# A change to a kernel

A Trainium2 kernel in Tile for eight cores. Each change is traced through the code before it is run; then its result is given, and at the end why.

## The inputs

From the reference program:

~~~python
kernel_name = 'mk_macaron_d1_jaxref_r4_582f08'
~~~

The reference program's inputs, by name, type and shape, before any split over the cores:

~~~text
L0_attn_query: bfloat16 [8, 1024, 256]
L0_attn_Wq: bfloat16 [256, 1024]
L0_attn_Wk: bfloat16 [256, 1024]
L0_attn_Wv: bfloat16 [256, 1024]
L0_attn_Wo: bfloat16 [1024, 256]
L0_attn_span_val: bfloat16 [1, 16, 1, 1]
L0_ffn_w_gate: bfloat16 [704, 256]
L0_ffn_w_up: bfloat16 [704, 256]
L0_ffn_w_down: bfloat16 [256, 704]
~~~

## The kernel

This version passes the check below.

~~~python
from concourse import bass, mybir
from concourse.masks import make_identity
DT = mybir.dt
BF, F32, F16, I16, I32 = DT.bfloat16, DT.float32, DT.float16, DT.int16, DT.int32
A = mybir.AluOpType
AF = mybir.ActivationFunctionType
PSUM = bass.MemoryType.PSUM
NT = 8
D = 256
FF = 704
H = 16
ROUND_C = 1.5 * 2.0**32
SUB = 2.0**14
def input_shard_spec():
    allm = ("core_a", "core_b", "hbm")
    return {
        "L0_attn_query": (allm, None, None),
        "L0_ffn_w_down": (allm, None),
    }
class K:
    def __init__(self, tc, ins, outs):
        self.tc, self.nc, self.ins, self.out = tc, tc.nc, ins, outs[0]
    def newton_rstd(self, var, n, eps):
        nc, sm = self.nc, self.small
        v = sm.tile([128, n], F32, name="nv")
        nc.gpsimd.tensor_scalar(out=v[:], in0=var, scalar1=eps, scalar2=None, op0=A.add)
        y = sm.tile([128, n], F32, name="ny")
        nc.gpsimd.tensor_tensor(out=y[:], in0=v[:], in1=self.mhalf[:, 0:n], op=A.pow)
        return y
    def ln_stats(self, src, tiles, need_bias):
        nc, sm = self.nc, self.small
        n = len(tiles)
        st = sm.tile([128, n, 6], F32, name="st")
        mv = sm.tile([128, n, 2], F32, name="mv")
        for i, t in enumerate(tiles):
            nc.vector.bn_stats(out=st[:, i, :], in_=src[:, t, :])
            nc.vector.bn_aggr(out=mv[:, i, :], in_=st[:, i, :])
        rs = self.newton_rstd(mv[:, :, 1], n, 1e-5)
        nb = None
        if need_bias:
            nm = sm.tile([128, n], F32, name="nm")
            nc.gpsimd.tensor_scalar(out=nm[:], in0=mv[:, :, 0], scalar1=-1.0, scalar2=None, op0=A.mult)
            nb = sm.tile([128, n], F32, name="nb")
            nc.gpsimd.tensor_tensor(out=nb[:], in0=nm[:], in1=rs[:], op=A.mult)
        return mv, rs, nb
    def quant(self, src, T, B, floor, tag):
        nc, qp = self.nc, self.qp
        n = 16 * B
        m = qp.tile([128, T, n], BF, name="m_" + tag)
        nc.vector.tensor_scalar(out=m[:].bitcast(I16), in0=src.bitcast(I16), scalar1=0x7FFF, scalar2=None,
                                op0=A.bitwise_and)
        w = 8 * B
        while w >= B:
            nc.vector.tensor_tensor(out=m[:, :, 0:w], in0=m[:, :, 0:w], in1=m[:, :, w : 2 * w], op=A.max)
            w //= 2
        sc = qp.tile([128, T, B], BF, name="sc_" + tag)
        nc.vector.tensor_scalar(out=sc[:], in0=m[:, :, 0:B], scalar1=SUB / 6.0, scalar2=SUB * floor,
                                op0=A.mult, op1=A.max)
        inv = qp.tile([128, T, B], BF, name="inv_" + tag)
        with nc.allow_low_precision("block scale kept in bf16"):
            nc.vector.reciprocal(out=inv[:], in_=sc[:])
        xn = qp.tile([128, T, n], F16, name="xn_" + tag)
        def bc(t):
            return t[:].unsqueeze(2).broadcast_to([128, T, 16, B])
        def v4(t):
            return t.rearrange("p t (j b) -> p t j b", b=B)
        nc.vector.tensor_tensor(out=v4(xn[:]), in0=v4(src), in1=bc(inv), op=A.mult)
        nc.vector.tensor_scalar(out=xn[:].bitcast(I16), in0=xn[:].bitcast(I16), scalar1=ROUND_C, scalar2=ROUND_C,
                                op0=A.add, op1=A.subtract)
        q = qp.tile([128, T, n], BF, name="q_" + tag)
        nc.vector.tensor_tensor(out=v4(q[:]), in0=v4(xn[:]), in1=bc(sc), op=A.mult)
        return q
    def quant_weight(self, src, P, T, out_view, M):
        nc, wp = self.nc, self.wprep
        m = wp.tile([128, T], F32, name="wm")
        nc.vector.tensor_reduce(out=m[0:P, :], in_=src, axis=mybir.AxisListType.X, op=A.max, apply_absolute_value=True)
        sc = wp.tile([128, T], F32, name="wsc")
        nc.vector.tensor_scalar(out=sc[0:P, :], in0=m[0:P, :], scalar1=SUB / 6.0, scalar2=SUB * 1e-12,
                                op0=A.mult, op1=A.max)
        inv = wp.tile([128, T], F32, name="winv")
        nc.vector.reciprocal(out=inv[0:P, :], in_=sc[0:P, :])
        xn = wp.tile([128, T, 16], F16, name="wxn")
        nc.vector.tensor_tensor(out=xn[0:P], in0=src, in1=inv[0:P, :].unsqueeze(2).broadcast_to([P, T, 16]), op=A.mult)
        nc.vector.tensor_scalar(out=xn[0:P].bitcast(I16), in0=xn[0:P].bitcast(I16), scalar1=ROUND_C,
                                scalar2=ROUND_C, op0=A.add, op1=A.subtract)
        nc.vector.tensor_tensor(
            out=out_view, in0=xn[0:P].rearrange("p (m b) j -> p m b j", m=M),
            in1=sc[0:P, :].rearrange("p (m b) -> p m b", m=M).unsqueeze(3).broadcast_to([P, M, T // M, 16]), op=A.mult)
    def wtile(self, shape, dt, name):
        return self.pf.tile(shape, dt, name=name, tag="f")
    def prep_weights(self):
        nc, tc, ins = self.nc, self.tc, self.ins
        pid = nc.sync.partition_id()
        gu = self.wprep.tile([128, 2, D], BF, name="gu")
        for m, key in enumerate(("L0_ffn_w_gate", "L0_ffn_w_up")):
            v = ins[key][:, :].rearrange("(b j) k -> j b k", j=16)
            for j2 in range(2):
                nc.sync.dma_start(out=gu[j2 * 44 : (j2 + 1) * 44, m, :],
                                  in_=v[bass.ds(pid * 2 + j2, 1), :, :].squeeze(0))
        x0 = self.x0
        qv = ins["L0_attn_query"][0].rearrange("(t p) d -> p t d", p=128)
        nc.scalar.dma_start(out=x0[:, 0:2, :], in_=qv[:, 0:2, :])
        wd = self.wprep.tile([32, FF], BF, name="wd")
        nc.scalar.dma_start(out=wd[:], in_=ins["L0_ffn_w_down"][:, :])
        self.span = self.const.tile([128, H], BF, name="span")
        nc.scalar.dma_start(out=self.span[:], in_=ins["L0_attn_span_val"][:, :, 0, 0].broadcast_to([128, H]))
        nc.scalar.dma_start(out=x0[:, 2:8, :], in_=qv[:, 2:8, :])
        guq = self.wprep.tile([128, 2, D], BF, name="guq")
        self.quant_weight(gu[0:88].rearrange("p m (b j) -> p (m b) j", j=16), 88, 32,
                          guq[0:88].rearrange("p m (j b) -> p m b j", j=16), 2)
        send1 = self.wprep.tile([128, 2, 2, 88], BF, name="send1")
        pt = self.wtile([128, 2, 2, 88], BF, "pt1")
        for m in range(2):
            for c in range(2):
                nc.tensor.transpose(pt[:, m, c, :], guq[0:88, m, 128 * c : 128 * c + 128], self.ident[0:88, 0:88])
        nc.vector.tensor_copy(out=send1[:], in_=pt[:])
        yield
        wdq = self.wprep.tile([32, FF], BF, name="wdq")
        self.quant_weight(wd[:].rearrange("p (b j) -> p b j", j=16), 32, 44,
                          wdq[:].rearrange("p (m j b) -> p m b j", j=16, m=1), 1)
        send2 = self.wprep.tile([128, 6, 32], BF, name="send2")
        pt2 = self.wtile([128, 6, 32], BF, "pt2")
        for c in range(6):
            lo = 128 * c if c < 5 else FF - 128
            nc.tensor.transpose(pt2[:, c, :], wdq[:, lo : lo + 128], self.ident[0:32, 0:32])
        nc.vector.tensor_copy(out=send2[:], in_=pt2[:])
        nc.vector.memset(send2[0:64, 5, :], 0.0)
        with tc.collective(replica_groups=[list(range(8))], shared_outs=[self.wgu[:], self.wdn[:]], sems=2) as cc:
            n1 = cc.remote_dma_broadcast_einops(self.wgu[:], send1[:].rearrange("p a b c -> p (a b c)"),
                                                remote_sem=cc.sems[0], repeat="R p f -> S p R f")
            n2 = cc.remote_dma_broadcast_einops(self.wdn[:], send2[:].rearrange("p a b -> p (a b)"),
                                                remote_sem=cc.sems[1], repeat="R p f -> S p R f")
            cc.wait_inc(cc.sems[0], n1, acquire=[self.wgu[:]])
            cc.wait_inc(cc.sems[1], n2, acquire=[self.wdn[:]])
    def load_weights(self):
        nc, ins = self.nc, self.ins
        wgu = self.wgu[:].rearrange("p r (m c n) -> p r m c n", m=2, c=2)
        for c in range(2):
            for m in range(2):
                nc.gpsimd.tensor_copy(out=self.wc[:, c, m, :].rearrange("p (r n) -> p r n", r=8), in_=wgu[:, :, m, c, :])
        for i, key in enumerate(("L0_attn_Wq", "L0_attn_Wk", "L0_attn_Wv")):
            nc.sync.dma_start(out=self.wqkv[:, i, :, :], in_=ins[key][:, :].rearrange("(c p) n -> p c n", p=128))
        nc.scalar.dma_start(out=self.wo[:], in_=ins["L0_attn_Wo"][:, :].rearrange("(c p) n -> p c n", p=128))
    def prep_mask(self):
        nc = self.nc
        span = self.span
        io = self.const.tile([128, NT], F32, name="io")
        nc.gpsimd.iota(io[:], pattern=[[128, NT]], base=0, channel_multiplier=1, allow_small_or_imprecise_dtypes=True)
        sp32 = self.const.tile([128, H], F32, name="sp32")
        nc.gpsimd.tensor_scalar(out=sp32[:], in0=span[:], scalar1=1024.0, scalar2=None, op0=A.mult)
        mk = self.mask
        nc.vector.tensor_tensor(out=mk[:], in0=sp32[:].unsqueeze(1).broadcast_to([128, NT, H]),
                                in1=io[:].unsqueeze(2).broadcast_to([128, NT, H]), op=A.add)
        nc.vector.tensor_scalar(out=mk[:], in0=mk[:], scalar1=1.0 / 33.0, scalar2=0.0, op0=A.mult, op1=A.max)
        nc.vector.tensor_scalar(out=mk[:], in0=mk[:], scalar1=1.0, scalar2=None, op0=A.min)
        nc.vector.tensor_scalar(out=self.vp[:, :, :, 64], in0=mk[:], scalar1=1e-8, scalar2=None, op0=A.add)
    def normalise(self, src, t, out, mv, rs, nb, i, act):
        nc = self.nc
        in0 = src[:, t, :]
        if len(out.shape) == 3:
            in0 = in0.rearrange("p (b j) -> p b j", j=16)
        if act:
            nc.scalar.activation(out=out, in_=in0, func=AF.Identity, scale=rs[:, i : i + 1], bias=nb[:, i : i + 1])
        else:
            nc.vector.tensor_scalar(out=out, in0=in0, scalar1=mv[:, i, 0:1], scalar2=rs[:, i : i + 1],
                                    op0=A.subtract, op1=A.mult)
    def ffn_x(self, src, tiles, act):
        nc = self.nc
        n = len(tiles)
        mv, rs, nb = self.ln_stats(src, tiles, act)
        xh = self.qp.tile([128, 2, D], BF, name="xh")
        for i, t in enumerate(tiles):
            self.normalise(src, t, xh[:, i, :].rearrange("p (j b) -> p b j", j=16), mv, rs, nb, i, act)
        xq = self.quant(xh[:, 0:n, :], n, 16, 1e-12, "x")
        xqT = self.act.tile([128, 2, 2, 128], BF, name="xqT", bufs=4)
        pt = self.pf.tile([128, 2, 2, 128], BF, name="ptx", tag="f")
        for i in range(n):
            for c in range(2):
                nc.tensor.transpose(pt[:, c, i, :], xq[:, i, 128 * c : 128 * c + 128], self.ident[:])
        self.copy(xqT[:, :, 0:n, :], pt[:, :, 0:n, :], act)
        self.xqT[tiles[0]] = xqT
        yield
    def copy(self, out, in_, act):
        if act:
            self.nc.scalar.copy(out=out, in_=in_)
        else:
            self.nc.vector.tensor_copy(out=out, in_=in_)
    def ffn_gu1(self, tiles):
        nc = self.nc
        xqT = self.xqT[tiles[0]]
        wgu = self.wgu[:].rearrange("p r (m c n) -> p r m c n", m=2, c=2)
        hh = self.qp.tile([128, 2, FF], BF, name="hh")
        self.hh[tiles[0]] = hh
        for i in range(2):
            for hf in range(2):
                pw = self.ps.tile([128, 2, 512], F32, name="gpw", tag="s")
                for m in range(2):
                    for c in range(2):
                        nc.tensor.matmul(pw[:, m, 0:352], lhsT=xqT[:, c, i, :],
                                         rhs=wgu[:, 4 * hf : 4 * hf + 4, m, c, :], start=(c == 0), stop=(c == 1))
                s = self.qp.tile([128, 352], BF, name="sg")
                nc.scalar.activation(out=s[:], in_=pw[:, 0, 0:352], func=AF.Silu)
                nc.vector.tensor_tensor(out=hh[:, i, 352 * hf : 352 * hf + 352], in0=s[:], in1=pw[:, 1, 0:352], op=A.mult)
                yield
    def ffn_gu2(self, tiles, wide=False):
        nc = self.nc
        xqT = self.xqT[tiles[0]]
        hh = self.qp.tile([128, 2, FF], BF, name="hh")
        self.hh[tiles[0]] = hh
        for i in range(len(tiles)):
            for k, (lo, w) in enumerate(((0, 256), (256, 256), (512, 192))):
                if wide and k % 2:
                    ps = self.ps.tile([128, 2, 512], F32, name="gpw", tag="s")[:, 0, :]
                else:
                    ps = self.pf.tile([128, 512], F32, name="gps", tag="f")[:]
                ps = ps.rearrange("p (m n) -> p m n", m=2)[:, :, 0:w]
                for c in range(2):
                    nc.tensor.matmul(ps, lhsT=xqT[:, c, i, :], rhs=self.wc[:, c, :, lo : lo + w],
                                     start=(c == 0), stop=(c == 1))
                th = self.qp.tile([128, 352], BF, name="th")
                nc.scalar.activation(out=th[:, 0:w], in_=ps[:, 0, :], func=AF.Tanh, scale=0.5)
                s = self.qp.tile([128, 352], BF, name="sg")
                nc.vector.scalar_tensor_tensor(out=s[:, 0:w], in0=th[:, 0:w], scalar=1.0, in1=ps[:, 0, :],
                                               op0=A.add, op1=A.mult)
                nc.vector.tensor_tensor(out=hh[:, i, lo : lo + w], in0=s[:, 0:w], in1=ps[:, 1, :], op=A.mult)
                yield
    def ffn_dn(self, tiles, finish, floor, split, act):
        nc = self.nc
        hh = self.hh[tiles[0]]
        n = len(tiles)
        wdn = self.wdn[:].rearrange("p r (c n) -> p r c n", c=6)
        if not split:
            hq = self.quant(hh[:, 0:n, :], n, 44, floor, "h")
        for i in range(n):
            if split:
                hqi = self.quant(hh[:, i : i + 1, :], 1, 44, floor, "h")[:, 0, :]
            else:
                hqi = hq[:, i, :]
            pt = self.pf.tile([128, 6, 128], BF, name="pth", tag="f")
            for c in range(6):
                lo = 128 * c if c < 5 else FF - 128
                nc.tensor.transpose(pt[:, c, :], hqi[:, lo : lo + 128], self.ident[:])
            hT = self.act.tile([128, 6, 128], BF, name="hT")
            self.copy(hT[:], pt[:], act)
            dps = self.pf.tile([128, 512], F32, name="dps", tag="f")
            for c in range(6):
                nc.tensor.matmul(dps[:, 0:D], lhsT=hT[:, c, :], rhs=wdn[:, :, c, :], start=(c == 0), stop=(c == 5))
            finish(tiles[i], dps[:, 0:D])
            yield
    def qkv(self, tiles):
        nc = self.nc
        t0 = tiles[0]
        mv, rs, nb = self.ln_stats(self.x1, tiles, True)
        xl = self.qp.tile([128, 2, D], BF, name="xl")
        for i, t in enumerate(tiles):
            self.normalise(self.x1, t, xl[:, i, :], mv, rs, nb, i, True)
        pool, tag = self.po, "o"
        pt = pool.tile([128, 2, 2, 128], BF, name="ptl", tag=tag)
        for i in range(2):
            for c in range(2):
                nc.tensor.transpose(pt[:, c, i, :], xl[:, i, 128 * c : 128 * c + 128], self.ident[:])
        xT = self.act.tile([128, 2, 2, 128], BF, name="xT")
        self.copy(xT[:], pt[:], True)
        yield
        for g in range(4):
            ps = self.ps.tile([128, 2, 2, 256], F32, name="qps", tag="s")
            for k in range(2):
                for m in range(2):
                    for c in range(2):
                        nc.tensor.matmul(ps[:, k, m, :],
                                         lhsT=self.wqkv[:, m, c, 128 * (2 * g + k) : 128 * (2 * g + k) + 128],
                                         rhs=xT[:, c, :, :], start=(c == 0), stop=(c == 1))
            nc.scalar.copy(out=self.qk[:, 2 * g : 2 * g + 2, :, 128 * t0 : 128 * t0 + 256], in_=ps[:])
            i, hf = divmod(g, 2)
            t = tiles[i]
            ps = pool.tile([128, 512], F32, name="vps", tag=tag)
            for c in range(2):
                nc.tensor.matmul(ps[:], lhsT=xT[:, c, i, :], rhs=self.wqkv[:, 2, c, 512 * hf : 512 * hf + 512],
                                 start=(c == 0), stop=(c == 1))
            nc.vector.tensor_tensor(out=self.vp[:, t, 8 * hf : 8 * hf + 8, 0:64],
                                    in0=ps[:].rearrange("p (h d) -> p h d", d=64),
                                    in1=self.mask[:, t, 8 * hf : 8 * hf + 8].unsqueeze(2).broadcast_to([128, 8, 64]),
                                    op=A.mult)
            yield
    def scores(self, tiles, chunks, hp):
        nc = self.nc
        t0, n = tiles[0], len(tiles)
        q0, q1 = 128 * t0, 128 * t0 + 128 * n
        P = self.pp.tile([128, 4, 2, 512], BF, name="P")
        for ci, (w, parts) in enumerate(chunks):
            sp = self.ps.tile([128, 2, 512], F32, name="sps", tag="s")
            for kt, off, lo in parts:
                for a in range(2):
                    r = slice(64 * a, 64 * a + 64)
                    nc.tensor.matmul(sp[:, a, off : off + 128 * n - lo],
                                     lhsT=self.qk[r, hp, 1, 128 * kt : 128 * kt + 128],
                                     rhs=self.qk[r, hp, 0, q0 + lo : q1], start=True, stop=True)
            nc.scalar.activation(out=P[:, ci, :, 0:w], in_=sp[:, :, 0:w], func=AF.Exp, scale=1.0 / 64)
            for kt, off, lo in parts:
                if kt >= t0:
                    dg = P[:, ci, :, off : off + 128]
                    nc.gpsimd.affine_select(out=dg, in_=dg, pattern=[[0, 2], [1, 128]], compare_op=A.is_ge,
                                            fill=0.0, base=0, channel_multiplier=-1)
        return P
    def attn(self, tiles):
        nc = self.nc
        t0, n = tiles[0], len(tiles)
        chunks, parts, off = [], [], 0
        for kt in range(tiles[-1] + 1):
            lo = max(0, 128 * (kt - t0))
            if off + 128 * n - lo > 512:
                chunks.append((off, parts))
                parts, off = [], 0
            parts.append((kt, off, lo))
            off += 128 * n - lo
        chunks.append((off, parts))
        where = {kt: (ci, off, lo) for ci, (_, parts) in enumerate(chunks) for kt, off, lo in parts}
        ot = self.act.tile([128, 8, 2, 128], BF, name="ot")
        Ps = {0: self.scores(tiles, chunks, 0)}
        for hp in range(8):
            if hp < 7:
                Ps[hp + 1] = self.scores(tiles, chunks, hp + 1)
            P = Ps.pop(hp)
            o = self.po.tile([128, 512], F32, name="ops", tag="o")
            for a in range(2):
                for i, t in enumerate(tiles):
                    for kt in range(t + 1):
                        ci, off, lo = where[kt]
                        off += 128 * i - lo
                        nc.tensor.matmul(o[:, 130 * a + 65 * i : 130 * a + 65 * i + 65],
                                         lhsT=P[:, ci, a, off : off + 128],
                                         rhs=self.vp[:, kt, 2 * hp + a, :], start=(kt == 0), stop=(kt == t))
            ov = o[:, 0:260].rearrange("p (a i d) -> p a i d", a=2, i=2)[:, :, 0:n, :]
            rec = self.small.tile([128, 2, 2], F32, name="rec")
            nc.vector.reciprocal(out=rec[:, :, 0:n], in_=ov[:, :, :, 64])
            on = self.qp.tile([128, 2, 2, 64], BF, name="on")
            nc.vector.tensor_tensor(out=on[:, 0:n].rearrange("p i a d -> p a i d"), in0=ov[:, :, :, 0:64],
                                    in1=rec[:, :, 0:n].unsqueeze(3).broadcast_to([128, 2, n, 64]), op=A.mult)
            pt = o[:, 264:392].bitcast(BF).rearrange("p (i q) -> p i q", i=2)
            for i in range(n):
                nc.tensor.transpose(pt[:, i, :], on[:, i, :, :].rearrange("p a d -> p (a d)"), self.ident[:])
            self.copy(ot[:, hp, 0:n, :], pt[:, 0:n, :], False)
            yield
        for i, t in enumerate(tiles):
            ps = self.po.tile([128, 512], F32, name="wops", tag="o")
            for hp in range(8):
                nc.tensor.matmul(ps[:, 0:D], lhsT=ot[:, hp, i, :], rhs=self.wo[:, hp, :], start=(hp == 0), stop=(hp == 7))
            nc.vector.tensor_tensor(out=self.x2[:, t, :], in0=self.x1[:, t, :], in1=ps[:, 0:D], op=A.add)
        yield
    def fin1(self, t, ps):
        self.nc.vector.scalar_tensor_tensor(out=self.x1[:, t, :], in0=ps, scalar=0.5 if t < 4 else 0.25, in1=self.x0[:, t, :],
                                            op0=A.mult, op1=A.add)
    def fin2(self, t, ps):
        self.nc.vector.scalar_tensor_tensor(out=self.xo[:, t, :], in0=ps, scalar=0.25,
                                            in1=self.x2[:, t, :], op0=A.mult, op1=A.add)
    def send(self, tiles):
        nc, tc = self.nc, self.tc
        n = len(tiles)
        every = self.gat.tile([128, 8, n * D], BF, name="every%d" % n)
        with tc.collective(replica_groups=[list(range(8))], shared_outs=[every[:]], sems=1) as cc:
            n1 = cc.remote_dma_broadcast_einops(every[:], self.xo[:, tiles[0] : tiles[0] + n, :].rearrange("p t d -> p (t d)"),
                                                remote_sem=cc.sems[0], repeat="R p f -> S p R f")
            cc.wait_inc(cc.sems[0], n1, acquire=[every[:]])
        for i, t in enumerate(tiles):
            nc.sync.dma_start(out=self.out[:, 128 * t : 128 * t + 128, :].rearrange("r p d -> p r d"),
                              in_=every[:, :, D * i : D * i + D])
    def run(self):
        from contextlib import ExitStack
        tc, nc = self.tc, self.nc
        with ExitStack() as es:
            pool = lambda name, bufs, **k: es.enter_context(tc.tile_pool(name=name, bufs=bufs, **k))
            self.const = pool("const", 1)
            self.wprep = pool("wprep", 1)
            self.small = pool("small", 3)
            self.qp = pool("qp", 2)
            self.act = pool("act", 2)
            self.pp = pool("pp", 3)
            self.ps = pool("ps", 2, space=PSUM)
            self.po = pool("po", 2, space=PSUM)
            self.pf = pool("pf", 2, space=PSUM)
            self.gat = pool("gat", 1)
            c = self.const
            self.ident = c.tile([128, 128], BF, name="ident")
            self.x0 = c.tile([128, NT, D], BF, name="x0")
            self.x1 = c.tile([128, NT, D], F32, name="x1")
            self.x2 = c.tile([128, NT, D], F32, name="x2")
            self.wc = c.tile([128, 2, 2, FF], BF, name="wc")
            self.hh = {}
            self.xo = c.tile([128, NT, D], BF, name="xo")
            self.xqT = {}
            self.wgu = c.tile([128, 8, 352], BF, name="wgu")
            self.wdn = c.tile([128, 8, 192], BF, name="wdn")
            self.wqkv = c.tile([128, 3, 2, 1024], BF, name="wqkv")
            self.wo = c.tile([128, 8, D], BF, name="wo")
            self.mask = c.tile([128, NT, H], F32, name="mask")
            self.vp = c.tile([128, NT, H, 65], BF, name="vp")
            self.qk = c.tile([128, 8, 2, 1024], BF, name="qk")
            make_identity(nc, self.ident[:])
            self.mhalf = c.tile([128, NT], F32, name="mhalf")
            nc.gpsimd.memset(self.mhalf[:], -0.5)
            blocks = [[2 * b, 2 * b + 1] for b in range(4)]
            def drain(*gens):
                for g in gens:
                    for _ in g:
                        pass
            def weave(*gens):
                live = [[g, n, 0] for g, n in gens]
                while live:
                    e = min(live, key=lambda e: e[2] / e[1])
                    e[2] += 1
                    try:
                        next(e[0])
                    except StopIteration:
                        live.remove(e)
            def seq(*gens):
                for g in gens:
                    yield from g
            x1 = lambda b: self.ffn_x(self.x0, blocks[b], True)
            gu1 = lambda b: self.ffn_gu1(blocks[b]) if b < 2 else self.ffn_gu2(blocks[b])
            dn1 = lambda b, split=False: self.ffn_dn(blocks[b], self.fin1, 1e-12 if b < 2 else 2e-12, split, True)
            qkv = lambda b: self.qkv(blocks[b])
            def f2(tiles, last=False):
                yield from self.ffn_x(self.x2, tiles, last)
                yield from self.ffn_gu2(tiles, last)
                yield from self.ffn_dn(tiles, self.fin2, 2e-12, False, last)
                self.send(tiles)
            pw = self.prep_weights()
            next(pw)
            drain(x1(0), pw, x1(1))
            self.load_weights()
            self.prep_mask()
            drain(gu1(0), x1(2), gu1(1), dn1(0, True), x1(3))
            weave((qkv(0), 5), (seq(gu1(2), dn1(1)), 8))
            weave((self.attn([0, 1]), 9), (gu1(3), 6))
            weave((qkv(1), 5), (dn1(2), 2))
            weave((self.attn([2, 3]), 9), (seq(dn1(3), f2([0, 1])), 11))
            drain(qkv(2), qkv(3))
            weave((self.attn([4, 5]), 9), (f2([2, 3]), 9))
            weave((self.attn([6]), 9), (f2([4, 5]), 9))
            weave((self.attn([7]), 9), (f2([6]), 5))
            drain(f2([7], True))
def kernel(tc, ins, outs):
    K(tc, ins, outs).run()
~~~

## The check

Each version is built for the chip and then run in the instruction-level simulator with its race detector on. The run must end, and the outputs must be finite and agree with the reference within bounds. A version can fail by a data race, a semaphore race, a deadlock, NaN or inf, wrong values, a read of memory that it has not written, or a refusal by the build. The simulator fills memory that was never written with NaN and refuses most reads of bytes that still belong to an earlier tile. Tile gives a tile its slot at its first write; tiles of one tag take their slots in the order in which the code first writes them, while other ready work may be reordered; a deadlock over slots is found when the kernel is built.

## Change 1, to the kernel above

~~~diff
--- before.py
+++ after.py
@@ -44,48 +44,65 @@
             nc.gpsimd.tensor_tensor(out=nb[:], in0=nm[:], in1=rs[:], op=A.mult)
         return mv, rs, nb
     def quant(self, src, T, B, floor, tag):
+        q = self.qp.tile([128, T, 16 * B], BF, name="q_" + tag)
+        for _ in self.quant_steps(src, T, B, floor, tag, q[:]):
+            pass
+        return q
+    def quant_steps(self, src, T, B, floor, tag, q):
         nc, qp = self.nc, self.qp
         n = 16 * B
         m = qp.tile([128, T, n], BF, name="m_" + tag)
         nc.vector.tensor_scalar(out=m[:].bitcast(I16), in0=src.bitcast(I16), scalar1=0x7FFF, scalar2=None,
                                 op0=A.bitwise_and)
+        yield
         w = 8 * B
         while w >= B:
             nc.vector.tensor_tensor(out=m[:, :, 0:w], in0=m[:, :, 0:w], in1=m[:, :, w : 2 * w], op=A.max)
             w //= 2
+            yield
         sc = qp.tile([128, T, B], BF, name="sc_" + tag)
         nc.vector.tensor_scalar(out=sc[:], in0=m[:, :, 0:B], scalar1=SUB / 6.0, scalar2=SUB * floor,
                                 op0=A.mult, op1=A.max)
+        yield
         inv = qp.tile([128, T, B], BF, name="inv_" + tag)
         with nc.allow_low_precision("block scale kept in bf16"):
             nc.vector.reciprocal(out=inv[:], in_=sc[:])
+        yield
         xn = qp.tile([128, T, n], F16, name="xn_" + tag)
         def bc(t):
             return t[:].unsqueeze(2).broadcast_to([128, T, 16, B])
         def v4(t):
             return t.rearrange("p t (j b) -> p t j b", b=B)
         nc.vector.tensor_tensor(out=v4(xn[:]), in0=v4(src), in1=bc(inv), op=A.mult)
+        yield
         nc.vector.tensor_scalar(out=xn[:].bitcast(I16), in0=xn[:].bitcast(I16), scalar1=ROUND_C, scalar2=ROUND_C,
                                 op0=A.add, op1=A.subtract)
-        q = qp.tile([128, T, n], BF, name="q_" + tag)
-        nc.vector.tensor_tensor(out=v4(q[:]), in0=v4(xn[:]), in1=bc(sc), op=A.mult)
-        return q
+        yield
+        nc.vector.tensor_tensor(out=v4(q), in0=v4(xn[:]), in1=bc(sc), op=A.mult)
+        yield
     def quant_weight(self, src, P, T, out_view, M):
         nc, wp = self.nc, self.wprep
         m = wp.tile([128, T], F32, name="wm")
         nc.vector.tensor_reduce(out=m[0:P, :], in_=src, axis=mybir.AxisListType.X, op=A.max, apply_absolute_value=True)
+        yield
         sc = wp.tile([128, T], F32, name="wsc")
         nc.vector.tensor_scalar(out=sc[0:P, :], in0=m[0:P, :], scalar1=SUB / 6.0, scalar2=SUB * 1e-12,
                                 op0=A.mult, op1=A.max)
+        yield
         inv = wp.tile([128, T], F32, name="winv")
+        yield
         nc.vector.reciprocal(out=inv[0:P, :], in_=sc[0:P, :])
+        yield
         xn = wp.tile([128, T, 16], F16, name="wxn")
         nc.vector.tensor_tensor(out=xn[0:P], in0=src, in1=inv[0:P, :].unsqueeze(2).broadcast_to([P, T, 16]), op=A.mult)
+        yield
         nc.vector.tensor_scalar(out=xn[0:P].bitcast(I16), in0=xn[0:P].bitcast(I16), scalar1=ROUND_C,
                                 scalar2=ROUND_C, op0=A.add, op1=A.subtract)
+        yield
         nc.vector.tensor_tensor(
             out=out_view, in0=xn[0:P].rearrange("p (m b) j -> p m b j", m=M),
             in1=sc[0:P, :].rearrange("p (m b) -> p m b", m=M).unsqueeze(3).broadcast_to([P, M, T // M, 16]), op=A.mult)
+        yield
     def wtile(self, shape, dt, name):
         return self.pf.tile(shape, dt, name=name, tag="f")
     def prep_weights(self):
@@ -105,42 +122,55 @@
         self.span = self.const.tile([128, H], BF, name="span")
         nc.scalar.dma_start(out=self.span[:], in_=ins["L0_attn_span_val"][:, :, 0, 0].broadcast_to([128, H]))
         nc.scalar.dma_start(out=x0[:, 2:8, :], in_=qv[:, 2:8, :])
+        self.gu, self.wd = gu, wd
+    def prep_gu(self):
+        nc, gu = self.nc, self.gu
         guq = self.wprep.tile([128, 2, D], BF, name="guq")
-        self.quant_weight(gu[0:88].rearrange("p m (b j) -> p (m b) j", j=16), 88, 32,
-                          guq[0:88].rearrange("p m (j b) -> p m b j", j=16), 2)
-        send1 = self.wprep.tile([128, 2, 2, 88], BF, name="send1")
+        yield from self.quant_weight(gu[0:88].rearrange("p m (b j) -> p (m b) j", j=16), 88, 32,
+                                     guq[0:88].rearrange("p m (j b) -> p m b j", j=16), 2)
+        self.send1 = self.wprep.tile([128, 2, 2, 88], BF, name="send1")
         pt = self.wtile([128, 2, 2, 88], BF, "pt1")
         for m in range(2):
             for c in range(2):
                 nc.tensor.transpose(pt[:, m, c, :], guq[0:88, m, 128 * c : 128 * c + 128], self.ident[0:88, 0:88])
-        nc.vector.tensor_copy(out=send1[:], in_=pt[:])
-        yield
+        yield
+        nc.vector.tensor_copy(out=self.send1[:], in_=pt[:])
+        yield
+    def prep_wd(self):
+        nc, wd = self.nc, self.wd
         wdq = self.wprep.tile([32, FF], BF, name="wdq")
-        self.quant_weight(wd[:].rearrange("p (b j) -> p b j", j=16), 32, 44,
-                          wdq[:].rearrange("p (m j b) -> p m b j", j=16, m=1), 1)
-        send2 = self.wprep.tile([128, 6, 32], BF, name="send2")
+        self.send2 = self.wprep.tile([128, 6, 32], BF, name="send2")
+        nc.vector.memset(self.send2[0:64, 5, :], 0.0)
+        yield from self.quant_weight(wd[:].rearrange("p (b j) -> p b j", j=16), 32, 44,
+                                     wdq[:].rearrange("p (m j b) -> p m b j", j=16, m=1), 1)
         pt2 = self.wtile([128, 6, 32], BF, "pt2")
         for c in range(6):
             lo = 128 * c if c < 5 else FF - 128
             nc.tensor.transpose(pt2[:, c, :], wdq[:, lo : lo + 128], self.ident[0:32, 0:32])
-        nc.vector.tensor_copy(out=send2[:], in_=pt2[:])
-        nc.vector.memset(send2[0:64, 5, :], 0.0)
+        yield
+        nc.vector.tensor_copy(out=self.send2[:, 0:5, :], in_=pt2[:, 0:5, :])
+        nc.vector.tensor_copy(out=self.send2[64:128, 5, :], in_=pt2[64:128, 5, :])
+        yield
+    def exchange(self):
+        tc = self.tc
         with tc.collective(replica_groups=[list(range(8))], shared_outs=[self.wgu[:], self.wdn[:]], sems=2) as cc:
-            n1 = cc.remote_dma_broadcast_einops(self.wgu[:], send1[:].rearrange("p a b c -> p (a b c)"),
+            n1 = cc.remote_dma_broadcast_einops(self.wgu[:], self.send1[:].rearrange("p a b c -> p (a b c)"),
                                                 remote_sem=cc.sems[0], repeat="R p f -> S p R f")
-            n2 = cc.remote_dma_broadcast_einops(self.wdn[:], send2[:].rearrange("p a b -> p (a b)"),
+            n2 = cc.remote_dma_broadcast_einops(self.wdn[:], self.send2[:].rearrange("p a b -> p (a b)"),
                                                 remote_sem=cc.sems[1], repeat="R p f -> S p R f")
             cc.wait_inc(cc.sems[0], n1, acquire=[self.wgu[:]])
             cc.wait_inc(cc.sems[1], n2, acquire=[self.wdn[:]])
     def load_weights(self):
         nc, ins = self.nc, self.ins
+        for i, key in enumerate(("L0_attn_Wq", "L0_attn_Wk", "L0_attn_Wv")):
+            nc.sync.dma_start(out=self.wqkv[:, i, :, :], in_=ins[key][:, :].rearrange("(c p) n -> p c n", p=128))
+        nc.scalar.dma_start(out=self.wo[:], in_=ins["L0_attn_Wo"][:, :].rearrange("(c p) n -> p c n", p=128))
+    def copy_weights(self):
+        nc = self.nc
         wgu = self.wgu[:].rearrange("p r (m c n) -> p r m c n", m=2, c=2)
         for c in range(2):
             for m in range(2):
                 nc.gpsimd.tensor_copy(out=self.wc[:, c, m, :].rearrange("p (r n) -> p r n", r=8), in_=wgu[:, :, m, c, :])
-        for i, key in enumerate(("L0_attn_Wq", "L0_attn_Wk", "L0_attn_Wv")):
-            nc.sync.dma_start(out=self.wqkv[:, i, :, :], in_=ins[key][:, :].rearrange("(c p) n -> p c n", p=128))
-        nc.scalar.dma_start(out=self.wo[:], in_=ins["L0_attn_Wo"][:, :].rearrange("(c p) n -> p c n", p=128))
     def prep_mask(self):
         nc = self.nc
         span = self.span
@@ -164,14 +194,16 @@
         else:
             nc.vector.tensor_scalar(out=out, in0=in0, scalar1=mv[:, i, 0:1], scalar2=rs[:, i : i + 1],
                                     op0=A.subtract, op1=A.mult)
-    def ffn_x(self, src, tiles, act):
+    def ffn_x(self, src, tiles, act, stats=None):
         nc = self.nc
         n = len(tiles)
-        mv, rs, nb = self.ln_stats(src, tiles, act)
+        mv, rs, nb = stats or self.ln_stats(src, tiles, act)
         xh = self.qp.tile([128, 2, D], BF, name="xh")
         for i, t in enumerate(tiles):
             self.normalise(src, t, xh[:, i, :].rearrange("p (j b) -> p b j", j=16), mv, rs, nb, i, act)
-        xq = self.quant(xh[:, 0:n, :], n, 16, 1e-12, "x")
+            yield
+        xq = self.qp.tile([128, 2, 16 * 16], BF, name="q_x")
+        yield from self.quant_steps(xh[:, 0:n, :], n, 16, 1e-12, "x", xq[:, 0:n, :])
         xqT = self.act.tile([128, 2, 2, 128], BF, name="xqT", bufs=4)
         pt = self.pf.tile([128, 2, 2, 128], BF, name="ptx", tag="f")
         for i in range(n):
@@ -424,12 +456,26 @@
                 yield from self.ffn_gu2(tiles, last)
                 yield from self.ffn_dn(tiles, self.fin2, 2e-12, False, last)
                 self.send(tiles)
-            pw = self.prep_weights()
-            next(pw)
-            drain(x1(0), pw, x1(1))
-            self.load_weights()
+            def alternate(*gens):
+                gens = list(gens)
+                while gens:
+                    for g in list(gens):
+                        try:
+                            next(g)
+                        except StopIteration:
+                            gens.remove(g)
+            self.prep_weights()
+            with tc.manual_schedule(engines={mybir.EngineType.DVE}):
+                st = [self.ln_stats(self.x0, blocks[b], b > 0) for b in range(2)]
+                xs = [self.ffn_x(self.x0, blocks[b], b > 0, st[b]) for b in range(2)]
+                alternate(self.prep_gu(), xs[0])
+                self.load_weights()
+                alternate(seq(self.prep_wd(), xs[1]), seq(gu1(0)))
+                self.exchange()
+            drain(gu1(1), dn1(0, True))
+            self.copy_weights()
             self.prep_mask()
-            drain(gu1(0), x1(2), gu1(1), dn1(0, True), x1(3))
+            drain(x1(2), x1(3))
             weave((qkv(0), 5), (seq(gu1(2), dn1(1)), 8))
             weave((self.attn([0, 1]), 9), (gu1(3), 6))
             weave((qkv(1), 5), (dn1(2), 2))
~~~

### Trace

1. The diff, hunk by hunk.
 - `quant` becomes a wrapper that allocates `q_<tag>` and drains `quant_steps`, which yields between the Vector instructions. Tags `m_`, `sc_`, `inv_`, `xn_` and `q_` stay in `qp`, two slots each.
 - `quant_weight` becomes a generator. Tags `wm`, `wsc`, `winv`, `wxn` are in `wprep`, one slot each.
 - `prep_weights` splits into loads, `prep_gu`, `prep_wd` and `exchange`. It touches `self.gu`, `self.wd`, `self.send1`, `self.send2`, PSUM tag `f`, and the collective that fills `wgu` and `wdn` on two semaphores.
 - `send2` gets its zero memset first, then two partial copies.
 - `load_weights` keeps the DMAs; `copy_weights` takes the four copies from `wgu` to `wc`.
 - `ffn_x` takes optional `stats`, yields more, and allocates `q_x` as `[128, 2, 256]`.
 - `run` gains `alternate` and `tc.manual_schedule` over DVE, and has a new order of calls.

2. `quant` and `quant_steps`. With T=1, B=44 the wrapper allocates `[128, 1, 704]`, as before. Halving runs w = 352, 176, 88, 44 for B=44 and w = 128, 64, 32, 16 for B=16; the arithmetic is unchanged. `v4(q)` now receives an AP, and the wrapper passes `q[:]`. `ffn_x` passes `xq[:, 0:n, :]`, so for n=1 the shape is `[128, 1, 256]`, and the later transposes read only `xq[:, i, ...]` for i below n. No unwritten element is read here.

3. `quant_weight` as a generator: is any caller left that only creates it? Both calls are `yield from self.quant_weight(...)`, so the body runs. The tags have one slot: `prep_gu` writes `wm` `[128, 32]`, then `prep_wd` writes `wm` `[128, 44]`. The first `alternate` finishes `prep_gu` before `prep_wd` starts, so every reader of the old tile is already traced. No cycle over these slots.

4. `prep_weights` no longer contains a `yield`, so the plain call `self.prep_weights()` executes it. `self.gu` and `self.wd` are set at its end, before `prep_gu` and `prep_wd` start. `self.span` is set there too, ahead of `prep_mask`.

5. `send2`. The memset covers partitions 0..63 of column block 5. The copies cover blocks 0..4 on all partitions and block 5 on 64..127. Together they fill all 6 × 32 columns. The read of `pt2[64:128, 5, :]` has the transpose of `wdq[:, 576:704]` behind it. The Vector copies read PSUM and write SBUF, which the Trainium skill's PSUM page allows. This closes.

6. `stats`. `st` holds `(mv, rs, nb)` tuples, which are truthy, so `stats or ...` keeps them. For block 0, `b > 0` is False: `nb` is None, and `normalise` with `act` False takes the Vector branch, which uses only `mv` and `rs`. For block 1 the bias is built and the Scalar branch uses it. `small` has 3 slots per tag and two sets are live. This closes.

7. First `alternate(self.prep_gu(), xs[0])`. PSUM tag `f` has two slots, and takes `pt1` and `ptx`; each is evacuated by a copy that does not depend on a third `f` tile. At its end `self.send1` is written and `self.xqT[0]` is set. A question is whether `gu1(0)` finds its `xqT`: `ffn_gu1` is a generator, so `self.xqT[tiles[0]]` is looked up at its first `next`, after that loop. It does.

8. Second `alternate(seq(self.prep_wd(), xs[1]), seq(gu1(0)))`, followed by `self.exchange()`. Round one:
 - `prep_wd` emits the `send2` memset and the `wm` reduce, then yields.
 - `gu1(0)` enters `ffn_gu1([0, 1])`, as `gu1` takes that path for b < 2. With i=0, hf=0 it allocates `gpw` and emits four matmuls with `rhs=wgu[:, 4 * hf : 4 * hf + 4, m, c, :]`, that is ranks 0..3, m and c in 0..1, 44 columns each: 176 columns... but the target is `pw[:, m, 0:352]`.

9. Resolving that count: `wgu` is `[128, 8, 352]` and 352 = m 2 × c 2 × n 88, so n is 88 and four ranks give 4 × 88 = 352 columns. This agrees with the target.

10. Who has written those bytes of `self.wgu`? It is created as `c.tile([128, 8, 352], BF, name="wgu")`, with no memset. Its only writer in the kernel is `cc.remote_dma_broadcast_einops(self.wgu[:], self.send1[:]...)`, now inside `exchange`. Before the change the sequence was `drain(x1(0), pw, x1(1))`, which ran the collective to the end, and only then `gu1(0)`. Now `exchange` is called after the `alternate` that drains `gu1(0)`.

11. Middle and last trips: the rounds give (i, hf) = (0, 0), (0, 1), (1, 0), (1, 1). `gu1(0)` has four steps, while `prep_wd` alone has more yields than that, so all 16 matmuls are traced during `prep_wd`. Every one precedes the collective in the code.

12. Could the schedule still put the collective first? Tile tracks dependencies in traced order: a read traced before a write makes a write-after-read edge, so the broadcast into `wgu` is held behind the matmuls. `tc.manual_schedule(engines={mybir.EngineType.DVE})` names only DVE, and the printed code does not show its internals; nothing in it supplies an earlier writer. `cc.wait_inc(cc.sems[0], n1, acquire=[self.wgu[:]])` also comes after. So the matmuls have no producer for `wgu`, which has no slot yet either, since the slot comes with the first write.

13. Is a cycle possible before that? `gpw` has two slots of tag `s`; each is freed by its Silu and the Vector multiply, traced in the same step. The next `gpw` waits only on earlier instructions. The DVE order given by the code puts no consumer before its producer. No deadlock is seen ahead of the read.

14. Remaining places. `wdn` is first read in `dn1(0, True)`, after `exchange`. `copy_weights` reads `wgu` after `exchange`, and `wc` is first read in `gu1(2)`, after that. `load_weights` writes `wqkv` and `wo`, first read in `qkv(0)` and `attn`. `x1(2)` and `x1(3)` now follow `gu1(1)` and `dn1(0)`, but precede `gu1(2)` and `gu1(3)`; `xqT` has four slots. These close.

15. Weighing: the one fault is certain on every schedule, since block 0's gate and up matmuls consume `wgu` before any core's broadcast has put anything there. Should the read execute at all, it would take NaN fill into the product; but the fault met first is the read itself of a tile never written. The forecast is a failure by an unwritten read, with NaN as the second possibility.

Verdict before the run: it reads memory that it has not written, or goes out of bounds (chance of passing: 3 in 100).

### Result

The version read memory that it had not written, or went out of bounds.

~~~text
concourse.bass_interp.WorkerFailure: Worker process crashed during simulation: 1 (exit code 1), 2 (exit code 1), 3 (exit code 1), 4 (exit code 1), 5 (exit code 1), 6 (exit code 1), 7 (exit code 1), 8 (exit code 1)
Worker 1 raised RuntimeError: Attempt to read data for sbuf tensor wgu_130 (id: 12) accessed memory that's uninitialized
(The other workers' errors are in this exception's `raised`, and on stderr.)
~~~

## Trying a fix

Step 10 found it: the message's `wgu_130` (id: 12), from Worker 1, is `self.wgu`, read by `gu1(0)` before `self.exchange()`. The repair must put the broadcast first. It needs `send2`, so the call belongs between `prep_wd` and the alternation of `xs[1]` with `gu1(0)`.

~~~diff
--- before.py
+++ after.py
@@ -471,6 +471,7 @@
                 alternate(self.prep_gu(), xs[0])
                 self.load_weights()
-                alternate(seq(self.prep_wd(), xs[1]), seq(gu1(0)))
+                drain(self.prep_wd())
                 self.exchange()
+                alternate(xs[1], gu1(0))
             drain(gu1(1), dn1(0, True))
             self.copy_weights()
~~~

Every matmul of `gu1(0)` now follows the broadcast and its `acquire` in the code, so it waits for filled bytes of `wgu`. `wdn` is read later still. Tile sizes and tags do not change. The new risk is the collective in the middle of the manually ordered DVE block, with DVE work after it that waits on all cores; `send1` and `send2` are complete before it, so no cycle is seen. A wrong value hidden by the first failure remains possible. Chance of passing: 86 in 100.

The patched version passed the check.

The pass confirms that the trace order was the fault; neither new order was tested alone, and the patched version was not run on a chip. The patch cures the fault. It gives up the overlap of `prep_wd` with `gu1(0)`, which now alternates with `xs[1]`. The `wgu` broadcast reads only `send1`, so a collective of its own after `alternate(self.prep_gu(), xs[0])` is another place.

## Why change 1 failed

The deciding rule is that a read waits only for what is traced before it. `cc.wait_inc` by default executes nothing: it declares that the semaphore will gain a count, and this core's later accesses of the `acquire=` buffers wait for it. In the original kernel, `drain(x1(0), pw, x1(1))` put the collective ahead of `gu1(0)`. A chip would be harmed too (not run): block 0's gate and up products would use whatever SBUF held.

The trace in hindsight. The forecast before change 1 was right, and steps 10 and 11 decided it. Recounted: 2 × 2 × 2 × 2 = 16 matmuls, and `prep_wd` has 9 yields against the four steps of `gu1(0)`.

Step 8's "44 columns each: 176 columns" is false; step 9 itself corrects it to 88 and 352. Step 10's "only writer" holds.

Step 12 left the internals of `manual_schedule` open. The result settles that they supply no earlier writer. Step 12's remark that `wgu` "has no slot yet either" played no part in the outcome. Step 13's absence of a deadlock fits the run having reached simulation, and the patched version passed with the collective in the middle of that block. Step 15's second possibility, NaN first, did not occur: the simulator stopped at the read.

To carry over. When a collective that fills a shared buffer is split off and moved, list every reader of that buffer, including ones inside generators drained in an interleaving, and check that the collective is traced before the first of them that needs the data it brings.
